# A change to a kernel

A Trainium2 kernel in raw Bass. Each change is traced through the code before it is run; then its result is given, and at the end why.

## The inputs

From the reference program:

~~~python
kernel_name = 'mk_hybrid_d2_jaxref_r8_b9fbe5'
~~~

The reference program's inputs, by name, type and shape:

~~~text
L0_attn_a_x: float32 [16, 256, 128]
L0_attn_a_ln_w: float32 [128]
L0_attn_a_ln_b: float32 [128]
L0_attn_a_w_qkv: float32 [128, 192]
L0_attn_a_w_out: float32 [64, 128]
L0_attn_b_Wg: float32 [128, 128]
L0_attn_b_Wc: float32 [128, 128]
L0_attn_b_w1: float32 [128, 128]
L0_attn_b_w2: float32 [128, 128]
L0_attn_b_w3: float32 [128, 128]
L0_attn_b_ln_w: float32 [128]
L0_attn_b_ffn_w: float32 [128]
L0_ffn_router_w: float32 [160, 128]
L0_ffn_expert_bias: float32 [160]
L0_ffn_w_gate: float32 [160, 64, 128]
L0_ffn_w_down: float32 [160, 128, 64]
L0_ffn_w_gate_shared: float32 [64, 128]
L0_ffn_w_down_shared: float32 [128, 64]
L1_attn_a_W_in: float32 [128, 512]
L1_attn_a_b_in: float32 [512]
L1_attn_a_conv_w: float32 [256, 1, 4]
L1_attn_a_conv_b: float32 [256]
L1_attn_a_A: float32 [256, 16]
L1_attn_a_C: float32 [256, 16]
L1_attn_a_Dp: float32 [256]
L1_attn_a_W_out: float32 [256, 128]
L1_attn_a_b_out: float32 [128]
L1_attn_b_wq: float32 [128, 128]
L1_attn_b_wk: float32 [128, 128]
L1_attn_b_wv: float32 [128, 128]
L1_attn_b_wo: float32 [128, 128]
L1_ffn_W_r: float32 [128, 128]
L1_ffn_W_k: float32 [128, 128]
L1_ffn_W_v: float32 [128, 128]
L1_ffn_mu_r: float32 [128]
L1_ffn_mu_k: float32 [128]
~~~

## The kernel

This version passes the check below. Parts that the changes do not touch are left out, as marked.

~~~python
from contextlib import ExitStack
import concourse.bass as bass
from concourse import mybir
F32 = mybir.dt.float32
BF16 = mybir.dt.bfloat16
I32 = mybir.dt.int32
ACT = mybir.ActivationFunctionType
ALU = mybir.AluOpType
AX = mybir.AxisListType
P = 128
D = 128
SEQ = 256
# ... lines 13 to 16 left out
STEPS = TILES // TPI
W = TPI * P
EPS = 1e-5
RMS_EPS = 1e-6
DH = 8
SPLIT = 6 * DH
HROWS = 64
NEG = -1.0e30
START = 2
class Signal:
    def __init__(self, nc, ctx, name, per=1, steps=STEPS, start=START):
        self.sem = ctx.enter_context(nc.semaphore(name))
        self.per, self.steps, self.start = per, steps, start
    def at(self, run, i, c=None):
        return i * self.per + (self.start + run * self.steps * self.per + (self.per if c is None else c))
# ... lines 32 to 36 left out
def program(nc, a):
    ctx = ExitStack()
    with ctx:
# ... lines 40 to 42 left out
        def signal(name, per=1, steps=STEPS, start=START):
            s = Signal(nc, ctx, name, per, steps, start)
            signals.append(s)
            return s
        def semaphore(name):
            return ctx.enter_context(nc.semaphore(name))
        psum = ctx.enter_context(nc.psum_tensor("psum", [P, 8, 512], F32))
# ... lines 50 to 67 left out
        def view(shape, dt=F32, at=None):
            n = 1
            for k in shape[1:]:
                n *= k
            words = n if dt in (F32, I32) else (n + 1) // 2
            o = used[0] if at is None else at
            used[0] = o + words
            assert used[0] <= ARENA, used[0]
            v = arena[0:shape[0], o:o + words]
            if dt != F32:
                v = v.bitcast(dt)
            if len(shape) > 2:
                names = [f"d{k}" for k in range(len(shape) - 1)]
                v = v.rearrange("p (" + " ".join(names) + ") -> p " + " ".join(names),
                                **{m: k for m, k in zip(names[1:], shape[2:])})
            return v
# ... lines 84 to 117 left out
        def stand(eng):
            eng.sem_inc(stood, 1)
        def inverse_deviations(pool, i, r, second=None):
            pool.wait_ge(f_mv.sem, f_mv.at(r, i))
            stand(pool)
            scale, offset = (1.0, EPS) if second is None else (1.0 + second, EPS * second)
            pool.tensor_scalar(rstd[:], mv[:, :, 1], scale, offset, ALU.mult, ALU.add).then_inc(f_rstd.sem, 1)
            pool.wait_ge(f_rstd.sem, f_rstd.at(r, i, 1))
            stand(pool)
            pool.tensor_tensor(rstd[:], rstd[:], minus_half[:, 0:TPI], ALU.pow).then_inc(f_rstd.sem, 1)
        def deviations(act, i, r, offset, second=0.0):
            act.wait_ge(f_mv.sem, f_mv.at(r, i))
            act.activation(rstd[:], mv[:, :, 1], ACT.Sqrt, scale=1.0 + second, bias=offset).then_inc(f_rstd.sem, 1)
# ... lines 131 to 138 left out
        QN = view([P, 2, TPI, 8, DH])
        R1 = view([P, 64, DH])
        HML = view([P, 64, 3, DH], BF16)
# ... lines 142 to 145 left out
        VP = view([P, 2, TPI, 8, 32])
        PR = view([P, 2, 4, 384])
# ... lines 148 to 164 left out
        a_av = signal("a_av", 4, start=START + 4)
# ... lines 166 to 169 left out
        def cos_vector(dve, layer):
# ... lines 171 to 173 left out
            def squares(s):
# ... lines 175 to 177 left out
                dve.tensor_reduce(SS, SQ.rearrange("p t (h d) -> p t h d", d=DH), AX.X, ALU.add).then_inc(a_ss.sem, 1)
            def normal(s):
# ... lines 180 to 183 left out
                for k in range(2):
                    dve.tensor_tensor(
                        QN[:, k], QKV[:, :, 64 * k:64 * k + 64].rearrange("p t (h d) -> p t h d", d=DH),
                        RN[:, :, 8 * k:8 * k + 8].unsqueeze(3).broadcast_to([P, TPI, 8, DH]), ALU.mult).then_inc(link.sem, link.one())
# ... lines 188 to 198 left out
            def divide(i):
                dve.wait_ge(a_av.sem, a_av.at(0, i))
# ... lines 201 to 229 left out
            with dve.Fori(1, STEPS // 2 - 2) as i2:
                for u in range(2):
                    step(i2 * 2 + u, u)
# ... lines 233 to 236 left out
        def psum_b16(bank):
            return psum[:, bank, :].bitcast(BF16).rearrange("p (c q) -> p c q", q=SEQ)
# ... lines 239 to 247 left out
        def cos_scalar(act, layer):
            def tokens(s):
                act.wait_ge(f_xt_ps.sem, f_xt_ps.at(layer, s))
                act.wait_ge(a_qkv_ps.sem, a_qkv_ps.before(0, s))
                act.activation(XT[:], psum[:, 0, :], ACT.Identity, scale=ln_w[:, 0:1], bias=ln_b[:, 0:1]).then_inc(f_xt.sem, 1)
# ... lines 253 to 271 left out
            def weigh(i, n):
                act.wait_ge(a_sc.sem, a_sc.at(0, i, n + 1))
                act.wait_ge(a_av.sem, a_av.at(0, i, n - 1))
                act.activation(PR[:, n % 2], psum[:, 4:8, 0:384], ACT.Exp, scale=8.0).then_inc(a_exp.sem, 1)
            def step(i, u, left=STEPS):
                weigh(i, 0)
                weigh(i, 1)
                if left >= 2:
                    tokens(i + 2)
                weigh(i, 2)
                if left >= 2:
                    projected(i + 2)
                if left >= 1:
                    rows(i + 1)
                weigh(i, 3)
                if left >= 1:
                    queries(i + 1, 1 - u)
                if left >= 2:
                    roots(i + 2)
            tokens(0)
            projected(0)
            roots(0)
            rows(0)
            queries(0, 0)
            tokens(1)
            projected(1)
            roots(1)
            with act.Fori(0, STEPS // 2 - 2) as i2:
                for u in range(2):
                    step(i2 * 2 + u, u)
            for i in range(STEPS - 4, STEPS):
                step(i, i % 2, left=STEPS - 1 - i)
        def cos_gpsimd(pool, layer):
            pool.memset(VP, 0.0).then_inc(constants, 1)
            pool.memset(Qs, 0.0).then_inc(constants, 1)
            pool.memset(Ks, 0.0).then_inc(constants, 1)
            pool.wait_ge(constants, 17)
            def norm(s):
                inverse_deviations(pool, s, layer, second=EPS)
            def values(s, u):
                pool.wait_ge(a_qkv.sem, a_qkv.at(0, s))
                pool.wait_ge(a_av.sem, a_av.before(0, s - 1))
                stand(pool)
                for n in range(4):
                    pool.tensor_copy(VP[:, u, :, n:8:4, DH * n:DH * n + DH],
                                     QKV[:, :, 128:192].rearrange("p t (h d) -> p t h d", d=DH)[:, :, n:8:4, :]).then_inc(a_vp.sem, 1)
            norm(0)
            values(0, 0)
            norm(1)
            values(1, 1)
            norm(2)
            with pool.Fori(0, STEPS // 2 - 2) as i2:
                for u in range(2):
                    norm(i2 * 2 + u + 3)
                    values(i2 * 2 + u + 2, u)
            norm(STEPS - 1)
            values(STEPS - 2, 0)
            values(STEPS - 1, 1)
        def rows_of(x, u, k):
            return x[:, :, DH * u:DH * (u + k)].rearrange("p n (k d) -> p n k d", d=DH)
        def query_rows(dve, parts, rows, n, done):
            for part, u, k in ((0, 0, 3), (1, 3, 2), (2, 5, 1)):
                dve.tensor_copy(rows_of(rows, u, k), parts[:, :, part, :].unsqueeze(2).broadcast_to([P, n, k, DH])).then_inc(done.sem, 1)
        def key_rows(act, parts, rows, done):
            for u, k in ((0, 3), (3, 2), (5, 1)):
                act.activation(rows_of(rows, u, k), parts[:, :, 0:k, :], ACT.Copy).then_inc(done.sem, 1)
# ... lines 338 to 343 stand in the diff
        def head_of(n, r):
            return 4 * r + (n + r + 1) % 4
        def weigh_values(pe, n, vp, pr, between=None):
            for half in range(2):
                for kt in range(2):
                    if between is not None and half + kt:
                        between()
                    for r in range(4):
# ... lines 352 to 358 stand in the diff
        def cos_tensor(pe, layer):
            pe.wait_ge(constants, 17)
            def project(s):
                pe.wait_ge(f_xt.sem, f_xt.at(layer, s))
                pe.wait_ge(a_qt.sem, a_qt.before(0, s - 1))
                pe.wait_ge(a_kt.sem, a_kt.before(0, s - 1))
                for j in range(TPI):
                    mm = pe.matmul(psum[:, 1 + j // 2, 192 * (j % 2):192 * (j % 2) + 192], XT[:, P * j:P * j + P],
                                   w_qkv[:], start=True, stop=True, skip_group_check=True)
                mm.then_inc(a_qkv_ps.sem, 1)
            def transposes(s):
                pe.wait_ge(a_qrows.sem, a_qrows.at(0, s))
                pe.wait_ge(a_krows.sem, a_krows.at(0, s))
                for b in range(2):
                    for k, rows in ((0, Qs), (1, Ks)):
                        if b:
                            done = (a_qt, a_kt)[k]
                            pe.wait_ge(done.sem, done.at(0, s, 1))
                        for c in range(4):
                            for t in range(2):
                                h = (2 * b + t) * 8 + 2 * c
                                mm = pe.transpose(psum_b16(1 + k)[:, c, P * t:P * t + P],
                                                  rows[:, h:h + 2, :].rearrange("p h k -> p (h k)"), identb[:])
                        mm.then_inc(a_tr.sem, 1)
            def scores(i, u, n):
                if n == 0:
                    pe.wait_ge(a_qt.sem, a_qt.at(0, i))
                    pe.wait_ge(a_kt.sem, a_kt.at(0, i))
                pe.wait_ge(a_exp.sem, a_exp.at(0, i, n))
                for r in range(4):
                    b, h = head_of(n, r) // 8, head_of(n, r) % 8
                    c, lo = h // 2, HROWS * (h % 2)
                    head_scores(pe, 4 + r, KT[lo:lo + HROWS, u, b, c], QT[lo:lo + HROWS, u, b, c], SPLIT)
                for r in range(4):
                    mm = mask_scores(pe, 4 + r)
                mm.then_inc(a_sc.sem, 1)
            def values(i, u, n):
                pe.wait_ge(a_exp.sem, a_exp.at(0, i, n + 1))
# ... lines 397 to 403 stand in the diff
                    for t in range(2):
                        mm = pe.matmul(psum[:, 0, P * (2 * b + t):P * (2 * b + t) + P], OT[:, P * t:P * t + P],
                                       w_out[:, b, :], start=True, stop=True, skip_group_check=True)
                mm.then_inc(a_y.sem, 1)
            def step(i, u, first=False, left=STEPS):
                scores(i, u, 0)
                scores(i, u, 1)
                if not first:
                    output(i - 1)
                values(i, u, 0)
                scores(i, u, 2)
                if left >= 2:
                    pe.wait_ge(a_x.sem, a_x.before(0, i))
                    front_tensor(pe, i + 2, layer)
                values(i, u, 1)
                if left >= 2:
                    project(i + 2)
                scores(i, u, 3)
                values(i, u, 2)
                if left >= 1:
                    if left >= 2:
                        pe.wait_ge(a_qkv.sem, a_qkv.at(0, i + 2))
                    transposes(i + 1)
                values(i, u, 3)
            front_tensor(pe, 0, layer)
            project(0)
            pe.wait_ge(a_qkv.sem, a_qkv.at(0, 0))
            transposes(0)
            front_tensor(pe, 1, layer)
            pe.wait_ge(a_qt.sem, a_qt.at(0, 0))
            pe.wait_ge(a_kt.sem, a_kt.at(0, 0))
            project(1)
            step(0, 0, first=True)
            step(1, 1)
            with pe.Fori(1, STEPS // 2 - 2) as i2:
                for u in range(2):
                    step(i2 * 2 + u, u)
            for i in range(STEPS - 4, STEPS):
                step(i, i % 2, left=STEPS - 1 - i)
            output(STEPS - 1)
        def earlier(layer):
            return LAYERS[:layer].count(LAYERS[layer])
        def experts_before(layer):
            return LAYERS[:layer].count("moe") - 1
        def front_run(layer):
            return sum(k != "moe" for k in LAYERS[:layer])
        f_link = signal("f_link", 7)
        f_mv = signal("f_mv")
        f_rstd = signal("f_rstd", 2)
        f_xn = signal("f_xn", TPI)
        f_xt_ps = signal("f_xt_ps")
        f_xt = signal("f_xt")
        def front_stats(dve, i, r):
# ... lines 457 to 460 left out
            stand(dve)
# ... lines 462 to 518 left out
        def glru_vector(dve, i, run, ahead, between):
# ... lines 520 to 524 left out
            stand(dve)
# ... lines 526 to 528 left out
            between(0)
# ... lines 530 to 533 left out
            between(1)
# ... lines 535 to 538 left out
            between(2)
# ... lines 540 to 546 left out
        def glru_scalar(act, i):
# ... lines 548 to 550 left out
            act.activation(XT[:], psum[:, 0, :], ACT.Copy, scale=rms_w[:, 0:1]).then_inc(f_xt.sem, 1)
# ... lines 552 to 554 left out
            act.activation(KEEP, psum[:, 1, :], ACT.Sigmoid, scale=-1.0).then_inc(g_beta.sem, 1)
# ... lines 556 to 559 left out
            act.activation(RMS, psum[:, 3, :], ACT.Sqrt, bias=rms_eps[:, 0:1], scale=1.0 / D).then_inc(g_rms.sem, 1)
# ... lines 561 to 563 left out
        def glru_tensor(pe, i, between):
# ... lines 565 to 569 left out
            between(0)
            pe.wait_ge(g_sq.sem, g_sq.at(0, i))
            pe.matmul(psum[:, 3, :], ones[:], HSQ, start=True, stop=True).then_inc(g_ms.sem, 1)
            between(1)
# ... lines 574 to 577 left out
            between(2)
            pe.wait_ge(g_gate.sem, g_gate.at(0, i))
            for j in range(TPI):
                s = slice(P * j, P * j + P)
                pe.matmul(psum[:, 6, s], HX[:, s], ident[:], start=True, stop=False, skip_group_check=True)
                mm = pe.matmul(psum[:, 6, s], GATE[:, s], w2_t[:], start=False, stop=True, skip_group_check=True)
# ... lines 584 to 602 left out
        def ffn_vector(dve, layer):
# ... lines 604 to 606 left out
            def step(i, left=STEPS):
                last = left == 0
# ... lines 609 to 613 left out
                if not last:
# ... lines 615 to 636 left out
        def ffn_scalar(act, layer):
# ... lines 638 to 642 left out
            def previous(i):
                act.wait_ge(f_xt.sem, f_xt.at(r, i))
                act.wait_ge(h_rk.sem, h_rk.before(run, i))
                for m in range(2):
                    act.activation(MIX[:, m], XS[:, :, 0:SEQ], ACT.Copy, scale=one_minus_mu[:, m:m + 1]).then_inc(h_prev.sem, 1)
            def step(i, last):
# ... lines 649 to 652 left out
                if not last:
# ... lines 654 to 665 left out
        def ffn_tensor(pe, layer):
            r, run = front_run(layer), earlier(layer)
            def step(i, last):
# ... lines 669 to 675 left out
                if not last:
# ... lines 677 to 775 left out
        def mamba_scalar(act, layer):
# ... lines 777 to 794 left out
            def recur(g, first, last):
                for t in range(first, last):
# ... lines 797 to 819 left out
                    sp.dma_start(H16[:, HALF * g + s, :], H[STATE * s:STATE * s + STATE, g, :]).then_inc(m_gather, 16)
            spread(0)
            spread(1)
            collect(0)
            sp.wait_ge(m_gather, 16 * HALF)
            collect(1)
        def mamba_tensor(pe, layer):
            r = front_run(layer)
            with pe.Fori(0, STEPS) as i:
                front_tensor(pe, i, r)
                pe.wait_ge(f_xt.sem, f_xt.at(r, i))
                pe.wait_ge(m_xp.sem, m_xp.before(0, i))
                for e in range(2 * E2):
                    mm = pe.matmul(psum[:, 1 + e, :], w_in[:, e, :], XT[:], start=True, stop=True)
                mm.then_inc(m_in.sem, 1)
                pe.wait_ge(m_conv.sem, m_conv.at(0, i))
                pe.wait_ge(m_u.sem, m_u.before(0, i))
                for e in range(E2):
                    mm = pe.matmul(psum[0:STATE, 5, :], m_a[:, e, :], XCS[:, e].rearrange("p b q -> p (b q)"), start=(e == 0), stop=(e == E2 - 1))
                mm.then_inc(m_u_ps.sem, 1)
            def output(i):
                pe.wait_ge(m_ym.sem, m_ym.before(0, i))
                for e in range(E2):
                    mm = pe.matmul(psum[:, 1 + e, :], m_ct[:, e, :], H16[:, bass.ds(i * 2, 2), :].rearrange("p b q -> p (b q)"), start=True, stop=True)
                mm.then_inc(m_y_ps.sem, 1)
                pe.wait_ge(m_ym.sem, m_ym.at(0, i))
                pe.wait_ge(m_x.sem, m_x.before(0, i))
                for j in range(TPI):
                    s = slice(P * j, P * j + P)
                    for e in range(E2):
                        mm = pe.matmul(psum[:, 3, s], YM[:, e, s], m_wo[:, e, :], start=(e == 0), stop=(e == E2 - 1), skip_group_check=True)
                mm.then_inc(m_out.sem, 1)
            for g in range(2):
                pe.wait_ge(m_gather, 16 * HALF * (g + 1))
                with pe.Fori(g * STEPS // 2, (g + 1) * STEPS // 2) as i:
                    output(i)
        used[0] = 0
        NH = 16
        w_qkvt = weight("w_qkvt", [D, 3 * D])
        w_ot = weight("w_ot", [D, D])
        cos = weight("cos", [P, TPI, DH // 2])
        sin = weight("sin", [P, 2, TPI, DH // 2])
        MROW = SPLIT
        SCORE_K = SPLIT + 3
        QKV3 = view([P, 3, TPI, D])
        RT = view([P, 2, TPI, NH, DH])
        RU = view([P, 2, TPI, NH, DH])
        RL = view([P, 2 * TPI * NH, DH])
        RH = view([P, 2 * TPI * NH, 3, DH], BF16)
        QS2 = view([P, TPI * NH, HROWS], BF16)
        KS2 = view([P, TPI * NH, HROWS], BF16)
# ... lines 871 to 877 stand in the diff
        ML = view([P, TPI * NH])
        r_zero = semaphore("r_zero")
        r_link = signal("r_link", 10)
        r_qkv_ps = signal("r_qkv_ps", TPI)
        r_qkv = signal("r_qkv", TPI)
        r_split = signal("r_split")
        r_vp = signal("r_vp", 4)
        r_qrows = signal("r_qrows", 3)
        r_krows = signal("r_krows", 3)
        r_tr = signal("r_tr", 12)
        r_qt = signal("r_qt", 8, start=START + 8)
        r_kt = signal("r_kt", 4, start=START + 4)
        r_s1 = signal("r_s1", 2 * NH)
        r_max = signal("r_max", 4 * NH)
# ... lines 892 to 897 stand in the diff
        r_y = signal("r_y")
        r_x = signal("r_x")
        TURN_BANKS = (1, 2, 4, 5, 6, 7, 1, 2, 1, 2, 1, 2)
        def rope_vector(dve, layer):
            r = front_run(layer)
            def front(s):
                front_vector(dve, s, r)
            def turn(s):
                link = Order(r_link, 0, s)
                dve.wait_ge(r_qkv.sem, r_qkv.at(0, s))
                for k in range(2):
                    x = QKV3[:, k].rearrange("p t (h d) -> p t h d", d=DH // 2)
                    xh = QKV3[:, k].rearrange("p t (h u d) -> p t h u d", u=2, d=DH // 2)
                    c = cos[:].unsqueeze(2).broadcast_to([P, TPI, 2 * NH, DH // 2])
                    dve.tensor_tensor(RT[:, k].rearrange("p t h (u d) -> p t (h u) d", u=2), x, c, ALU.mult).then_inc(link.sem, link.one())
                    for h in range(2):
                        sn = sin[:, h].unsqueeze(2).broadcast_to([P, TPI, NH, DH // 2])
                        dve.tensor_tensor(RU[:, k, :, :, 4 * h:4 * h + 4], xh[:, :, :, 1 - h, :], sn, ALU.mult).then_inc(link.sem, link.one())
                dve.wait_ge(link.sem, link.so_far())
                dve.tensor_tensor(RT, RT, RU, ALU.add).then_inc(link.sem, link.one())
                dve.wait_ge(link.sem, link.so_far())
                split3(dve, link, RT.rearrange("p s t h d -> p (s t h) d"), RL, RH, r_split, r_krows, 0, s)
                dve.wait_ge(r_split.sem, r_split.at(0, s))
                dve.wait_ge(r_tr.sem, r_tr.before(0, s))
                query_rows(dve, RH[:, 0:TPI * NH], QS2, TPI * NH, r_qrows)
                link.close()
            def largest(s, heads):
                for m in heads:
                    b, h, bank = m // NH, m % NH, 1 + m % 2
                    dve.wait_ge(r_s1.sem, r_s1.at(0, s, m + 1))
                    dve.tensor_reduce(MX[:, 2 * b, h:h + 1], psum[:, bank, 0:128], AX.X, ALU.max, negate=True).then_inc(r_max.sem, 1)
                    dve.tensor_reduce(MX[:, 2 * b + 1, h:h + 1], psum[:, bank, 128:384], AX.X, ALU.max, negate=True).then_inc(r_max.sem, 1)
            def largest_rows(s):
                dve.wait_ge(r_max.sem, r_max.at(0, s))
                m = MX.rearrange("p t h -> p (t h)")
                dve.wait_ge(r_tr.sem, r_tr.at(0, s, 8))
                dve.tensor_copy(QS2[:, :, MROW], m).then_inc(r_mrows.sem, 1)
                dve.wait_ge(r_mrows.sem, r_mrows.at(0, s, 1))
                dve.tensor_tensor(ML, m, QS2[:, :, MROW], ALU.subtract).then_inc(r_mrows.sem, 1)
                dve.wait_ge(r_mrows.sem, r_mrows.at(0, s, 2))
                dve.tensor_copy(QS2[:, :, MROW + 1], ML).then_inc(r_mrows.sem, 1)
                dve.wait_ge(r_mrows.sem, r_mrows.at(0, s, 3))
                dve.tensor_tensor(ML, ML, QS2[:, :, MROW + 1], ALU.subtract).then_inc(r_mrows.sem, 1)
                dve.wait_ge(r_mrows.sem, r_mrows.at(0, s, 4))
                dve.tensor_copy(QS2[:, :, MROW + 2], ML).then_inc(r_mrows.sem, 1)
            def divide(i, b):
                dve.wait_ge(r_av.sem, r_av.at(0, i, 4 * b + 4))
                dve.wait_ge(r_ot.sem, r_ot.at(0, i, b))
                dve.reciprocal(REC2, psum[:, 3, 256:512]).then_inc(r_rec.sem, 1)
                dve.wait_ge(r_rec.sem, r_rec.at(0, i, b + 1))
                dve.wait_ge(r_y.sem, r_y.before(0, i))
                dve.tensor_tensor(OT2[:, b], psum[:, 3, 0:256], REC2, ALU.mult).then_inc(r_ot.sem, 1)
            def keys(s, u):
                for k in range(4):
                    dve.wait_ge(r_tr.sem, r_tr.at(0, s, 2 * k + 2))
                    dve.wait_ge(r_sc.sem, r_sc.before(0, s - 1))
                    dve.tensor_copy(KT2[:, u, k // 2, 4 * (k % 2):4 * (k % 2) + 4], psum_b16(TURN_BANKS[2 * k + 1])).then_inc(r_kt.sem, 1)
# ... lines 955 to 967 left out
                    largest_rows(i + 1)
                if left >= 2:
                    turn(i + 2)
                divide(i, 1)
                if left >= 2:
                    keys(i + 2, u)
                if left >= 3:
                    front(i + 3)
            front(0)
            turn(0)
            front(1)
            keys(0, 0)
            largest(0, range(2 * NH))
            largest_rows(0)
            turn(1)
            front(2)
            keys(1, 1)
            step(0, 0, first=True)
            step(1, 1)
            with dve.Fori(1, STEPS // 2 - 2) as i2:
                for u in range(2):
                    step(i2 * 2 + u, u)
            for i in range(STEPS - 4, STEPS):
                step(i, i % 2, left=STEPS - 1 - i)
            add(STEPS - 1)
            dve.wait_ge(r_x.sem, r_x.end(0))
        def rope_scalar(act, layer):
            r = front_run(layer)
            def tokens(s):
                act.wait_ge(f_xt_ps.sem, f_xt_ps.at(r, s))
                act.wait_ge(r_qkv_ps.sem, r_qkv_ps.before(0, s))
                act.activation(XT[:], psum[:, 0, :], ACT.Copy).then_inc(f_xt.sem, 1)
            def projected(s, j):
                act.wait_ge(r_qkv_ps.sem, r_qkv_ps.at(0, s, j + 1))
                if j == 0:
                    act.wait_ge(r_split.sem, r_split.before(0, s))
                    act.wait_ge(r_vp.sem, r_vp.before(0, s))
                act.activation(QKV3[:, :, j, :], psum[:, max(0, j - 1), 0:384].rearrange("p (s c) -> p s c", s=3), ACT.Copy).then_inc(r_qkv.sem, 1)
            def rows(s):
                act.wait_ge(r_split.sem, r_split.at(0, s))
                act.wait_ge(r_tr.sem, r_tr.before(0, s))
                key_rows(act, RH[:, TPI * NH:], KS2, r_krows)
            def transposed(s, u, k):
                act.wait_ge(r_tr.sem, r_tr.at(0, s, k + 1))
                if k < 8:
                    b, hh = k // 4, k // 2 % 2
                    act.wait_ge(r_sc.sem, r_sc.before(0, s - 1))
                else:
                    b, hh = (k - 8) // 2, k % 2
                    act.wait_ge(r_s1.sem, r_s1.at(0, s))
# ... lines 1018 to 1046 stand in the diff
                if left >= 2:
                    rows(i + 2)
                    for k in range(0, 8, 2):
                        transposed(i + 2, u, k)
            tokens(0)
            for j in range(TPI):
                projected(0, j)
            rows(0)
            for k in range(0, 8, 2):
                transposed(0, 0, k)
            tokens(1)
            for j in range(TPI):
                projected(1, j)
            for k in range(8, 12):
                transposed(0, 0, k)
            rows(1)
            for k in range(0, 8, 2):
                transposed(1, 1, k)
            with act.Fori(0, STEPS // 2 - 2) as i2:
                for u in range(2):
                    step(i2 * 2 + u, u)
            for i in range(STEPS - 4, STEPS):
                step(i, i % 2, left=STEPS - 1 - i)
        def rope_gpsimd(pool, layer):
            r = front_run(layer)
            pool.memset(VP2, 0.0).then_inc(r_zero, 1)
            pool.memset(QS2, 0.0).then_inc(r_zero, 1)
            pool.memset(KS2, 0.0).then_inc(r_zero, 1)
            pool.wait_ge(r_zero, 3)
            pool.memset(KS2[:, :, MROW:MROW + 3], 1.0).then_inc(r_zero, 1)
            pool.wait_ge(r_zero, 4)
            def norm(s):
                inverse_deviations(pool, s, r)
            def values(s, u):
                pool.wait_ge(r_qkv.sem, r_qkv.at(0, s))
                pool.wait_ge(r_av.sem, r_av.before(0, s - 1))
                stand(pool)
# ... lines 1084 to 1089 stand in the diff
            values(1, 1)
# ... lines 1091 to 1101 stand in the diff
            def project(s, j):
                if j == 0:
                    pe.wait_ge(f_xt.sem, f_xt.at(r, s))
                elif j == 1:
                    pe.wait_ge(r_qkv.sem, r_qkv.at(0, s, 1))
                else:
                    pe.wait_ge(r_max.sem, r_max.before(0, s))
                    pe.wait_ge(r_qt.sem, r_qt.at(0, s - 1, 4))
                    pe.wait_ge(r_kt.sem, r_kt.at(0, s - 1))
                pe.matmul(psum[:, max(0, j - 1), 0:384], XT[:, P * j:P * j + P], w_qkvt[:], start=True, stop=True, skip_group_check=True).then_inc(r_qkv_ps.sem, 1)
            def transposes(s, k):
                if k == 0:
                    pe.wait_ge(r_qrows.sem, r_qrows.at(0, s))
                    pe.wait_ge(r_krows.sem, r_krows.at(0, s))
                if k == 8:
                    pe.wait_ge(r_mrows.sem, r_mrows.at(0, s))
                if k == 2:
                    pe.wait_ge(r_exp.sem, r_exp.before(0, s - 1))
                elif k == 7:
                    pe.wait_ge(r_kt.sem, r_kt.at(0, s, 1))
                elif k in (0, 1) or k > 5:
                    pe.wait_ge(r_qt.sem, r_qt.at(0, s, {0: 0, 1: 0, 6: 1}.get(k, max(4, k - 5))))
                if k == 8:
                    pe.wait_ge(r_kt.sem, r_kt.at(0, s))
                b, hh, rows = (k // 4, k // 2 % 2, (QS2, KS2)[k % 2]) if k < 8 else ((k - 8) // 2, k % 2, QS2)
                for c in range(4):
                    for t in range(2):
                        h = (2 * b + t) * NH + 8 * hh + 2 * c
                        mm = pe.transpose(psum_b16(TURN_BANKS[k])[:, c, P * t:P * t + P],
                                          rows[:, h:h + 2, :].rearrange("p h k -> p (h k)"), identb[:])
                mm.then_inc(r_tr.sem, 1)
            def head(t, u, b, h):
                return t[HROWS * (h % 2):HROWS * (h % 2) + HROWS, u, b, h // 2]
            def largest(s, u, heads):
                for m in heads:
                    b, h, bank = m // NH, m % NH, 1 + m % 2
                    if m == 0:
                        pe.wait_ge(r_qt.sem, r_qt.at(0, s, 4))
                        pe.wait_ge(r_kt.sem, r_kt.at(0, s))
                    pe.wait_ge(r_max.sem, r_max.at(0, s, 2 * (m - 1)))
                    q, kk = head(QT2, u, b, h), head(KT2, u, b, h)
                    pe.matmul(psum[:, bank, 0:128], q[0:SPLIT, 0:128], kk[0:SPLIT, 0:128], start=True, stop=False, skip_group_check=True)
                    pe.matmul(psum[:, bank, 128:384], q[0:SPLIT, 128:256], kk[0:SPLIT, :], start=False, stop=False, skip_group_check=True)
                    v = psum[:, bank, 0:384].rearrange("p (a q) -> p a q", q=P)[:, 0:3:2, :]
                    pe.matmul(v, identb[:], mask_qk[:].unsqueeze(1).broadcast_to([P, 2, P]), start=False, stop=True, skip_group_check=True).then_inc(r_s1.sem, 1)
            def scores(i, u, g, between=None):
                b, n = g // 4, g % 4
                if g == 0:
                    pe.wait_ge(r_qt.sem, r_qt.at(0, i))
# ... lines 1151 to 1170 stand in the diff
                    mm = pe.matmul(psum[:, 0, P * j:P * j + P], OT2[:, j // 2, P * (j % 2):P * (j % 2) + P], w_ot[:],
                                   start=True, stop=True, skip_group_check=True)
                mm.then_inc(r_y.sem, 1)
            def step(i, u, first=False, left=STEPS):
                heads = iter(range(2 * NH))
                def one():
                    largest(i + 1, 1 - u, [next(heads)])
                if left >= 1:
# ... lines 1179 to 1188 stand in the diff
                        pe.wait_ge(r_x.sem, r_x.before(0, i))
                        pe.wait_ge(r_qkv.sem, r_qkv.before(0, i + 2))
                        front_tensor(pe, i + 2, r)
                    if g in (2, 3) and left >= 2:
                        project(i + 2, g - 2)
                    if g == 4 and left >= 2:
                        project(i + 2, 2)
                        project(i + 2, 3)
                    if g in (6, 7) and left >= 1:
                        for k in range(2):
                            transposes(i + 1, 8 + 2 * (g - 6) + k)
                    if between is not None:
                        one()
                    values(i, u, g, between)
                if left >= 2:
                    for k in range(8):
                        transposes(i + 2, k)
            front_tensor(pe, 0, r)
            for j in range(TPI):
                project(0, j)
            pe.wait_ge(r_qkv.sem, r_qkv.at(0, 0))
            for k in range(8):
                transposes(0, k)
            front_tensor(pe, 1, r)
            project(1, 0)
            project(1, 1)
            largest(0, 0, range(2 * NH))
            project(1, 2)
            project(1, 3)
            pe.wait_ge(r_qkv.sem, r_qkv.at(0, 1))
            for k in range(8, 12):
                transposes(0, k)
            for k in range(8):
                transposes(1, k)
            step(0, 0, first=True)
            step(1, 1)
            with pe.Fori(1, STEPS // 2 - 2) as i2:
                for u in range(2):
                    step(i2 * 2 + u, u)
            for i in range(STEPS - 4, STEPS):
                step(i, i % 2, left=STEPS - 1 - i)
            output(STEPS - 1)
        NE = 160
        TOPK = 8
        INTER = 64
        ROUTED_SCALE = 2.5
        HALVES = 2
        HTILES = TILES // HALVES
        HSTEPS = STEPS // HALVES
        GROUP = 4
# ... lines 1239 to 1335 left out
        def route_stats(dve, run, h):
# ... lines 1337 to 1341 left out
            stand(dve)
# ... lines 1343 to 1356 left out
        def route_vector(dve, run, i, last, between):
# ... lines 1358 to 1362 left out
            if not last:
# ... lines 1364 to 1369 left out
            stand(dve)
# ... lines 1371 to 1373 left out
            stand(dve)
# ... lines 1375 to 1389 left out
            stand(dve)
# ... lines 1391 to 1395 left out
            stand(dve)
# ... lines 1397 to 1400 left out
            between()
# ... lines 1402 to 1405 left out
        def route_half(dve, run, h, between):
            route_stats(dve, run, h)
            normalise(dve, run, HSTEPS * h)
            for i in range(HSTEPS * h, HSTEPS * h + HSTEPS):
                route_vector(dve, run, i, i == HSTEPS * h + HSTEPS - 1, lambda: between(i))
# ... lines 1411 to 1434 left out
        def place(dve, run, t):
# ... lines 1436 to 1441 left out
            stand(dve)
# ... lines 1443 to 1471 left out
        def summed(dve, t, run):
            dve.wait_ge(g_sum.sem, g_sum.at(run, t))
            stand(dve)
        def dispatch(pool, run, h):
            for t in range(HTILES * h, HTILES * h + HTILES):
                pool.wait_ge(e_xn.sem, e_xn.at(run, t // TPI))
                pool.wait_ge(s_idx.sem, s_idx.at(run, t // TPI))
                stand(pool)
# ... lines 1480 to 1482 left out
        def gather(pool, run, h):
            for p in range(UNROLL):
                pool.wait_ge(c_st[p].sem, c_st[p].end(HALVES * run + h))
            for t in range(HTILES * h, HTILES * h + HTILES):
                pool.wait_ge(g_sum.sem, g_sum.at(run, t - TPI))
                stand(pool)
# ... lines 1489 to 1546 left out
        def experts_sync(sp, run, h):
# ... lines 1548 to 1555 left out
            for p in range(UNROLL):
                if hr:
                    sp.wait_ge(c_y.sem, c_y.at(hr - 1, GSTEPS - 1, p + 1))
                stand(sp)
                weights_of(0, p)
            with sp.Fori(0, GSTEPS - 1) as g:
                for p in range(UNROLL):
                    sp.wait_ge(c_y.sem, c_y.at(hr, g, p + 1))
                    stand(sp)
                    weights_of(g + 1, p)
        LOGITS = (6, 2)
        def route_tensor(pe, run, h, between):
# ... lines 1568 to 1574 left out
            for i in range(HSTEPS * h, HSTEPS * h + HSTEPS):
                pe.wait_ge(e_xt.sem, e_xt.at(run, i))
                pe.wait_ge(e_logit.sem, e_logit.before(run, i))
                for j in range(TPI):
                    o = psum[:, LOGITS[j // 2], NE * (j % 2):NE * (j % 2) + NE]
                    mm = pe.matmul(o, EXT[:, P * j:P * j + P], router_t[:], start=True, stop=True, skip_group_check=True)
                mm.then_inc(e_lg.sem, 1)
                pe.wait_ge(e_he.sem, e_he.before(run, i))
                for j in range(TPI):
                    mm = pe.matmul(psum[:, 1, INTER * j:INTER * j + INTER], EXT[:, P * j:P * j + P], sh_gate[:], start=True, stop=True, skip_group_check=True)
# ... lines 1585 to 1589 left out
                stand(pe)
# ... lines 1591 to 1593 left out
                between(i)
                pe.wait_ge(e_ht.sem, e_ht.at(run, i))
                pe.wait_ge(e_x.sem, e_x.before(run, i))
                for j in range(TPI):
                    mm = pe.matmul(psum[:, 5, P * j:P * j + P], HT[:, P * j:P * j + P], sh_down[:], start=True, stop=True, skip_group_check=True)
                mm.then_inc(e_y.sem, 1)
        def count(pe, run, h):
# ... lines 1601 to 1605 left out
            pe.matmul(psum[:, 7, 0:NE], ident[:], FIRST, start=True, stop=True, skip_group_check=True)
            for q in range(GROUP):
                mm = pe.matmul(psum[0:1, 4, P * q:P * q + P], EXPERT_COL[:, q:q + 1], ident[:], start=True, stop=True, skip_group_check=True)
            mm.then_inc(o_row.sem, 1)
        def rank(pe, run, t):
            if t % HTILES:
                pe.wait_ge(s_slotm.sem, s_slotm.at(run, t - 1))
                pe.matmul(psum[:, 7, 0:NE], other_tokens[:], MASK[:, t - 1, :], start=False, stop=True, skip_group_check=True)
            pe.matmul(psum[:, 7, 0:NE], earlier_tokens[:], MASK[:, t, :], start=False, stop=True, skip_group_check=True).then_inc(s_a.sem, 1)
        def experts_tensor(pe, run, h):
# ... lines 1616 to 1622 left out
            def inner(g, p):
# ... lines 1624 to 1626 left out
                for q in range(GROUP):
                    o, lo = P * (q // 2), INTER * (q % 2)
                    mm = pe.matmul(psum[lo:lo + INTER, 2 + 5 * (p % 2), o:o + P], EWB[:, p, q, 0:INTER], XSBT[:, p, P * q:P * q + P],
                                   start=True, stop=True, skip_group_check=True, tile_position=(0, lo))
                mm.then_inc(c_h.sem, 1)
            def results(g, p):
                pe.wait_ge(c_he.sem, c_he.at(hr, g, p + 1))
                pe.wait_ge(c_ysb.sem, c_ysb.at(hr, g, p - 1))
                for q in range(GROUP):
                    c, lo = P * (q // 2), INTER * (q % 2)
                    mm = pe.matmul(psum[:, 3 + 2 * (p % 2) + q % 2, c:c + P], HEB[lo:lo + INTER, p % 2, c:c + P],
                                   EWB[lo:lo + INTER, p, q, INTER:EW], start=True, stop=True, skip_group_check=True, tile_position=(lo, 0))
# ... lines 1639 to 1835 left out
        def _(pool):
# ... lines 1837 to 1839 left out
            for n in range(4):
                pool.memset(ones4[:, n, DH * n:DH * n + DH], 1.0).then_inc(constants, 1)
# ... lines 1842 to 1874 left out
def layout(inputs):
# ... lines 1876 to 1920 left out
    order = np.concatenate([np.arange(0, DH, 2), np.arange(1, DH, 2)])
    rows = (np.arange(D // DH)[:, None] * DH + order[None]).reshape(-1)
    out["w_qkvt"] = contiguous(np.concatenate([w("wq")[rows], w("wk")[rows], w("wv")], 0).T)
    out["w_ot"] = contiguous(w("wo").T)
    powers = np.arange(0, DH, 2, dtype=np.float32) / np.float32(DH)
# ... lines 1926 to 1948 left out
~~~

## The check

Each version is built for the chip and then run in the instruction-level simulator with its race detector on. The run must end, and the outputs must be finite and agree with the reference within bounds. A version can fail by a data race, a semaphore race, a deadlock, NaN or inf, wrong values, a read of memory that it has not written, or a refusal by the build. The simulator fills memory that was never written with NaN and refuses most reads of bytes that still belong to an earlier tile.

## Change 1, to the kernel above

~~~diff
--- before.py
+++ after.py
@@ -338,6 +338,10 @@
         def head_scores(pe, bank, kt, qt, k):
             pe.matmul(psum[:, bank, 0:256], kt[0:k, 0:128], qt[0:k, :], start=True, stop=False, skip_group_check=True)
             pe.matmul(psum[:, bank, 256:384], kt[0:k, 128:256], qt[0:k, 128:256], start=False, stop=False, skip_group_check=True)
+        def diagonal_first(pe, bank, kt, qt, k):
+            v = psum[:, bank, 0:384].rearrange("p (b q) -> p b q", q=P)
+            pe.matmul(v[:, 0:3:2, :], kt[0:k, 0:128], qt[0:k, :].rearrange("k (b q) -> k b q", q=P), start=True, stop=True, skip_group_check=True)
+            return pe.matmul(v[:, 1, :], kt[0:k, 128:256], qt[0:k, 128:256], start=True, stop=True, skip_group_check=True)
         def mask_scores(pe, bank):
             v = psum[:, bank, :].rearrange("p (a q) -> p a q", q=256)[:, :, 0:128]
             return pe.matmul(v, identb[:], mask_kq[:].unsqueeze(1).broadcast_to([P, 2, P]), start=False, stop=True, skip_group_check=True)
@@ -352,7 +356,7 @@
                         lo, hi = (0, 256) if kt == 0 else (128, 256)
                         mm = pe.matmul(psum[32 * r:32 * r + 32, 3, 256 * half + lo:256 * half + hi],
                                        ones4[:, head_of(n, r) % 4, :] if half else vp(kt, head_of(n, r)),
-                                       pr[:, r, 0:256] if kt == 0 else pr[:, r, 256:384],
+                                       pr(kt, r),
                                        start=(n == half == kt == 0), stop=(n == 3 and half == kt == 1),
                                        skip_group_check=True, tile_position=(0, 32 * r))
             return mm
@@ -397,7 +401,8 @@
                 if n == 0:
                     pe.wait_ge(a_vp.sem, a_vp.at(0, i))
                     pe.wait_ge(a_ot.sem, a_ot.before(0, i))
-                weigh_values(pe, n, lambda kt, h: VP[:, u, 2 * (h // 8) + kt, h % 8, :], PR[:, n % 2]).then_inc(a_av.sem, 1)
+                weigh_values(pe, n, lambda kt, h: VP[:, u, 2 * (h // 8) + kt, h % 8, :],
+                             lambda kt, r: PR[:, n % 2, r, 256 * kt:384 if kt else 256]).then_inc(a_av.sem, 1)
             def output(i):
                 pe.wait_ge(a_ot.sem, a_ot.at(0, i))
                 for b in range(2):
@@ -871,7 +876,8 @@
         QT2 = view([P, 2, 2, NH // 2, SEQ], BF16)
         KT2 = view([P, 2, 2, NH // 2, SEQ], BF16)
         VP2 = view([P, 2, TPI, NH, 32])
-        PR2 = view([P, 2, 4, 384])
+        PARTS = 4
+        PR2 = view([P, PARTS, 3, 4, P])
         REC2 = view([P, SEQ])
         OT2 = view([P, 2, SEQ])
         MX = view([P, TPI, NH])
@@ -892,6 +898,7 @@
         r_mrows = signal("r_mrows", 5)
         r_sc = signal("r_sc", 8, start=START + 8)
         r_exp = signal("r_exp", 8, start=START + 8)
+        r_sel = signal("r_sel", 8)
         r_av = signal("r_av", 8, start=START + 8)
         r_rec = signal("r_rec", 2)
         r_ot = signal("r_ot", 2)
@@ -1018,29 +1025,29 @@
                 act.activation(QT2[:, u, b, 4 * hh:4 * hh + 4], psum_b16(TURN_BANKS[k]), ACT.Copy).then_inc(r_qt.sem, 1)
             def weigh(i, g):
                 act.wait_ge(r_sc.sem, r_sc.at(0, i, g + 1))
-                act.wait_ge(r_av.sem, r_av.at(0, i, g - 1))
-                act.activation(PR2[:, g % 2], psum[:, 4:8, 0:384], ACT.Exp, scale=DH ** -0.5).then_inc(r_exp.sem, 1)
+                act.wait_ge(r_av.sem, r_av.at(0, i, g - PARTS + 1))
+                act.activation(PR2[:, g % PARTS].rearrange("p b r q -> p r b q"), psum[:, 4:8, 0:384].rearrange("p r (b q) -> p r b q", q=P), ACT.Exp, scale=DH ** -0.5).then_inc(r_exp.sem, 1)
             def step(i, u, left=STEPS):
                 weigh(i, 0)
                 weigh(i, 1)
+                weigh(i, 2)
                 if left >= 2:
                     tokens(i + 2)
-                weigh(i, 2)
+                weigh(i, 3)
                 if left >= 2:
                     projected(i + 2, 0)
-                weigh(i, 3)
+                weigh(i, 4)
                 if left >= 2:
                     projected(i + 2, 1)
-                weigh(i, 4)
+                weigh(i, 5)
                 if left >= 2:
                     projected(i + 2, 2)
                     projected(i + 2, 3)
-                weigh(i, 5)
                 weigh(i, 6)
+                weigh(i, 7)
                 if left >= 1:
                     transposed(i + 1, 1 - u, 8)
                     transposed(i + 1, 1 - u, 9)
-                weigh(i, 7)
                 if left >= 1:
                     transposed(i + 1, 1 - u, 10)
                     transposed(i + 1, 1 - u, 11)
@@ -1084,6 +1091,13 @@
                 for n in range(4):
                     pool.tensor_copy(VP2[:, u, :, n:NH:4, DH * n:DH * n + DH],
                                      QKV3[:, 2].rearrange("p t (h d) -> p t h d", d=DH)[:, :, n:NH:4, :]).then_inc(r_vp.sem, 1)
+            def causal(i):
+                for g in range(8):
+                    pool.wait_ge(r_exp.sem, r_exp.at(0, i, g + 1))
+                    stand(pool)
+                    diagonal = PR2[:, g % PARTS, 0:2].rearrange("p b r q -> p (b r) q")
+                    pool.affine_select(diagonal, diagonal, [[0, 8], [1, P]], ALU.is_ge, 0.0, base=0,
+                                       channel_multiplier=-1).then_inc(r_sel.sem, 1)
             norm(0)
             values(0, 0)
             norm(1)
@@ -1091,11 +1105,16 @@
             norm(2)
             with pool.Fori(0, STEPS // 2 - 2) as i2:
                 for u in range(2):
+                    causal(i2 * 2 + u)
                     norm(i2 * 2 + u + 3)
                     values(i2 * 2 + u + 2, u)
+            causal(STEPS - 4)
             norm(STEPS - 1)
             values(STEPS - 2, 0)
+            causal(STEPS - 3)
             values(STEPS - 1, 1)
+            causal(STEPS - 2)
+            causal(STEPS - 1)
         def rope_tensor(pe, layer):
             r = front_run(layer)
             pe.wait_ge(r_zero, 4)
@@ -1151,20 +1170,20 @@
                     pe.wait_ge(r_kt.sem, r_kt.at(0, i))
                 pe.wait_ge(r_exp.sem, r_exp.at(0, i, g))
                 for rr in range(4):
-                    head_scores(pe, 4 + rr, head(KT2, u, b, head_of(n, rr)), head(QT2, u, b, head_of(n, rr)), SCORE_K)
+                    mm = diagonal_first(pe, 4 + rr, head(KT2, u, b, head_of(n, rr)), head(QT2, u, b, head_of(n, rr)), SCORE_K)
+                    if rr == 3:
+                        mm.then_inc(r_sc.sem, 1)
                     if between is not None:
                         between()
-                for rr in range(4):
-                    mm = mask_scores(pe, 4 + rr)
-                mm.then_inc(r_sc.sem, 1)
             def values(i, u, g, between=None):
                 b, n = g // 4, g % 4
-                pe.wait_ge(r_exp.sem, r_exp.at(0, i, g + 1))
+                pe.wait_ge(r_sel.sem, r_sel.at(0, i, g + 1))
                 if g == 0:
                     pe.wait_ge(r_vp.sem, r_vp.at(0, i))
                 if n == 0:
                     pe.wait_ge(r_ot.sem, r_ot.at(0, i, b))
-                weigh_values(pe, n, lambda kt, h: VP2[:, u, 2 * b + kt, h, :], PR2[:, g % 2], between).then_inc(r_av.sem, 1)
+                weigh_values(pe, n, lambda kt, h: VP2[:, u, 2 * b + kt, h, :],
+                             lambda kt, r: PR2[:, g % PARTS, 1, r, :] if kt else PR2[:, g % PARTS, 0:3:2, r, :], between).then_inc(r_av.sem, 1)
             def output(i):
                 pe.wait_ge(r_ot.sem, r_ot.at(0, i))
                 for j in range(TPI):
@@ -1179,10 +1198,12 @@
                     pe.wait_ge(r_qt.sem, r_qt.at(0, i + 1, 3))
                     pe.wait_ge(r_kt.sem, r_kt.at(0, i + 1, 3))
                 scores(i, u, 0)
+                some = one if left >= 1 else None
+                scores(i, u, 1, some)
                 for g in range(8):
                     between = one if g < 4 and left >= 1 else None
-                    if g < 7:
-                        scores(i, u, g + 1, between)
+                    if g < 6:
+                        scores(i, u, g + 2, some if g < 3 else None)
                     if g == 0 and not first:
                         output(i - 1)
                     if g == 1 and left >= 2:
~~~

### Trace

**Step 1. The diff in order.**
- New `diagonal_first`: two matmuls into columns 0:384 of one score bank, no mask.
- `weigh_values`: `pr` becomes a function `pr(kt, r)`. The cos `values` passes a lambda over `PR`.
- `PR2` becomes `[P, 4, 3, 4, P]`; `PARTS = 4`.
- New signal `r_sel`, 8 per step, default start 2.
- `weigh`: the `r_av` wait becomes `g - PARTS + 1`, and the output is permuted. The ACT `step` order shifts by one weigh.
- New `causal` on GpSimd, and its calls.
- `scores`: uses `diagonal_first`, drops `mask_scores`, moves the `r_sc` increment.
- `values`: waits on `r_sel` instead of `r_exp`, and reads `PR2` in three blocks.
- PE `step`: scores run two groups ahead, and head calls are redistributed.

**Step 2. Does `diagonal_first` place the blocks correctly?** `v` has blocks 0, 1, 2 of 128 columns. The first matmul has keys 0:128 and queries viewed as `[k, 2, 128]`, with output `v[:, 0:3:2, :]`. Block 0 is (k0,q0) and block 2 is (k0,q1). The second writes (k1,q1) into block 1. Both use `start=True`. The PSUM page of the Trainium skill says this clears bits over the bank and not data; neither result is accumulated onto, so the first keeps its values. All 384 columns are written, and ACT reads 0:384 only.

**Step 3. Exp output.** The input `"p r (b q) -> p r b q"` is [128,4,3,128]. The output view `"p b r q -> p r b q"` of `[3,4,128]` is [128,4,3,128] as well. There are three free dims on each side, and the partition stays in dim 0. The shapes agree.

**Step 4. Is the mask equivalent?** `diagonal = PR2[:, g % PARTS, 0:2]` covers blocks 0 and 1, merged to `[P, 8, 128]` since b steps 512 and r steps 128. Pattern `[[0, 8], [1, P]]` with `channel_multiplier=-1` gives q − k ≥ 0 as keep, 0.0 otherwise. Partition is key and column is query, so this is causal. Block 2 is entirely allowed. GpSimd touches SBUF only.
Removing the mask leaves future scores in the exponential. The row maximum is still taken under `mask_qk` in `largest`, so a future score may exceed it and exp may exceed 1. Overflow in fp32 would need a score gap near 88 · √8 ≈ 249 with DH = 8. No printed line suggests that for normalised inputs.

**Step 5. Values operands.** kt=0: `PR2[:, part, 0:3:2, r, :]` is [128,2,128], giving q0 then q1 against 256 output columns. kt=1: block 1, 128 columns against 128:256. Counts are 256 and 128. The output is two-dimensional and the moving operand three-dimensional; the element order is the same, and the operand is a start with steps and counts. In cos, `256 * kt:384 if kt else 256` yields 0:256 and 256:384, as before.

**Step 6. Slots of `PR2`.** `weigh(i, g)` writes slot g % 4 after `r_av.at(0, i, g - 3)`, i.e. after g − 3 values of step i. For g=4 that is 10+8i+1, so values 0 has finished. For g=0 it is 10+8i−3, so values 4 of step i−1, the last user of slot 0. At i=0 the wait is 7 against a base of 10. GpSimd's use of the slot lies between, since values g waits `r_sel.at(0, i, g + 1)` and the select waits `r_exp.at(0, i, g + 1)`. Dropping the PE wait on `r_exp` therefore loses nothing: the select runs after the exp. Increment counts are 8 per step for `r_sel`, matching per=8.

**Step 7. Score banks 4 to 7.** `scores(g)` waits `r_exp.at(0, i, g)`, so the exp of g−1 has finished reading. Running scores further ahead does not weaken that wait. `transposes(i+2, 2)`, into bank 4, waits for all exps of step i through `r_exp.before(0, s - 1)`.

**Step 8. Head count.** `largest` must consume exactly 32 heads. `scores(1, some)` takes 4; g=0,1,2 take 4 each, giving 16. Values for g=0..3 take one plus three, giving 16. The total is 32, and the iterator is not exhausted early. With left=0 both callbacks are None.

**Step 9. PE against ACT, middle trip.** scores 0, then scores 1 (needs exp 0), then g=0 scores 2 (exp 1), values 0. g=1: scores 3 needs exp 2; ACT now issues weigh 2 before `tokens(i + 2)`, so this closes. `front_tensor` follows and frees tokens. g=2: scores 4 needs weigh 3, after tokens; then project 0. g=3: scores 5 needs weigh 4, after `projected(i + 2, 0)`, available; project 1. g=4: scores 6 needs weigh 5, after projected 1, available; projects 2 and 3. g=5: scores 7 needs weigh 6, after projected 2 and 3, available. At g=7 transpose 10 needs `r_qt` 5, from transposed 8, now after weigh 7. Weigh 7 needs scores 7, issued at g=5, and values 3. No cycle there.

**Step 10. GpSimd order.** The loop does causal(i), norm(i+3), values(i+2). `values(i+2)` waits for AV of step i, which needs causal(i), issued earlier. causal(i) follows norm(i+2), which needs DVE statistics from the `front(i + 2)` closing DVE step i−1, and values(i+1), which needs step i−1 finished. Neither needs PE step i. `projected(i+2, 0)` needs `r_vp` of step i+1, issued before causal(i). At the tail, causal(S−4), norm(S−1), values(S−2), causal(S−3), values(S−1), causal(S−2), causal(S−1) covers every step once, in the same order.

**Step 11. PE against DVE.** Before `output(i - 1)` the PE now issues heads 0..7 rather than 0..3. Head 7 waits `r_max.at(0, s, 12)`, so DVE must have reduced heads 0..5. If DVE ran `add(i - 1)` (on `r_y`) after only four heads, this would be a cycle. The start of DVE's `step`, which sets that split, is left out, so it is not decided here. The later wait `r_x.before(0, i)` now has 16 heads issued before it instead of 12, which is looser. `divide(i, 0)` still follows values 3, by which point all 32 heads are issued, as before.

**Step 12. Space.** `PR2` grows from 3072 to 6144 words per partition, 12 KiB more. The printed rope views come to roughly 30,000 words (about 120 KB), with weights. ARENA's value is left out, so the limit cannot be compared.

**Step 13. Weighing.** Data placement, mask sense, slot reuse and semaphore counts all close. The riskiest new access is the in-place select on `PR2`, closed by `pool.wait_ge(r_exp.sem, r_exp.at(0, i, g + 1))` and the PE wait on `r_sel`. The remaining doubt is a deadlock around the eight heads ahead of `output(i - 1)`, which no printed line establishes. The forecast is a pass.

Verdict before the run: it passes the check (chance of passing: 66 in 100).

### Result

The version passed the check. It also gave the right result on a Trainium2 chip.

## Why change 1 passed

A near version deadlocked:

~~~text
DeadlockException: Deadlock detected!
simulate(): machine quiescent with 52 timeline(s) still parked — deadlock:
  core 0 I-17075: parked on SemWait { wait: SyncWait { sync_type: semaphore, id: 185, ant_name: Some("r_exp"), wait_mode: sem_ge_reg, wait_value: None, wait_reg: Some("Pool_tmp_17072") }, receive_overhead_ns: 8 }
  core 0 I-1732: parked on SemWait { wait: SyncWait { sync_type: semaphore, id: 106, ant_name: Some("phase_done"), wait_mode: sem_ge_imm, wait_value: Some(20), wait_reg: None }, receive_overhead_ns: 0 }
[cut]
~~~

From that version to this one (the hunks that bear on the fault; 7 others are left out):

~~~diff
--- before.py
+++ after.py
@@ -1022,26 +1027,26 @@
                 act.wait_ge(r_sc.sem, r_sc.at(0, i, g + 1))
                 act.wait_ge(r_av.sem, r_av.at(0, i, g - PARTS + 1))
-                act.activation(PR2[:, g % PARTS], psum[:, 4:8, 0:384], ACT.Exp, scale=DH ** -0.5).then_inc(r_exp.sem, 1)
+                act.activation(PR2[:, g % PARTS].rearrange("p b r q -> p r b q"), psum[:, 4:8, 0:384].rearrange("p r (b q) -> p r b q", q=P), ACT.Exp, scale=DH ** -0.5).then_inc(r_exp.sem, 1)
             def step(i, u, left=STEPS):
                 weigh(i, 0)
                 weigh(i, 1)
+                weigh(i, 2)
                 if left >= 2:
                     tokens(i + 2)
-                weigh(i, 2)
+                weigh(i, 3)
                 if left >= 2:
                     projected(i + 2, 0)
-                weigh(i, 3)
+                weigh(i, 4)
                 if left >= 2:
                     projected(i + 2, 1)
-                weigh(i, 4)
+                weigh(i, 5)
                 if left >= 2:
                     projected(i + 2, 2)
                     projected(i + 2, 3)
-                weigh(i, 5)
                 weigh(i, 6)
+                weigh(i, 7)
                 if left >= 1:
                     transposed(i + 1, 1 - u, 8)
                     transposed(i + 1, 1 - u, 9)
-                weigh(i, 7)
                 if left >= 1:
                     transposed(i + 1, 1 - u, 10)
~~~

The easiest place to break is the cross-queue order between PE and ACT once scores run two groups ahead. At g == 1 PE issues `scores(i, u, g + 2, ...)`, that is `scores(3)`, before `front_tensor(pe, i + 2, r)`. `scores(3)` holds at `r_exp.at(0, i, 3)`, which is 8i + 13 from a base of 8i + 10, so `weigh(i, 0)` to `weigh(i, 2)` must have finished.

Here ACT issues `weigh(i, 2)` ahead of `tokens(i + 2)`, so the wait can be met. Every later `weigh` except `weigh(i, 6)` also moves ahead of the call or calls that stood in front of it: `scores(4)` needs `weigh(i, 3)`, which stands before `projected(i + 2, 0)`, and so on.

The near version put `tokens(i + 2)` before `weigh(i, 2)`. ACT then waits on `f_xt_ps` for front tile i + 2. By its name that comes from `front_tensor`, whose body is left out and which PE, in the order printed for this version, reaches only after `scores(3)`. PE waits for ACT and ACT for PE, already in step 0. The message shows a GpSimd wait on `r_exp` through `Pool_tmp_17072`, likely `causal` at g = 2; the PE and ACT pair is not in the printed part.

The deciding rule is queue order: each queue stays at an unmet wait, so no wait may depend on an instruction behind it.

The trace in hindsight. The forecast was right. Step 9 decided it: "scores 3 needs exp 2; ACT now issues weigh 2 before `tokens(i + 2)`", the very order the near version lacked. Recounted: 16 + 16 = 32 heads, 8 heads before `output(i - 1)`, 16 against 12 before the `r_x` wait, and `PR2` growing from 3072 to 6144 words. Step 11 left the split of DVE's heads around `add` open, and step 12 left `ARENA` open, both on left-out lines; the pass settles both for this build. Step 10 rested on `before`, also left out. Step 4's overflow doubt rested on assumed input sizes and is settled only for the inputs run.

To carry over. When one engine is made to run a group further ahead, list for each wait it now meets earlier the instruction on the other queue that meets it, and check that nothing in front of that instruction needs work the first engine issues after the wait.
